# Attention phase: evacuation of the transposed K stacks moved from the Vector to the Scalar engine, with the release accounting of the shared transpose banks split per reader

A Trainium2 kernel in raw Bass, reviewed for correctness before it was run.

## The reference

~~~python
import numpy as np
import jax
import jax.numpy as jnp
def _softmax(x, axis=-1):
    return jax.nn.softmax(x, axis=axis)
def _gelu(x):
    return jax.nn.gelu(x, approximate=True)
def _silu(x):
    return jax.nn.silu(x)
def _sigmoid(x):
    return jax.nn.sigmoid(x)
def _layernorm(x, axis=-1, eps=1e-05):
    m = jnp.mean(x, axis=axis, keepdims=True)
    v = jnp.var(x, axis=axis, keepdims=True)
    return (x - m) / jnp.sqrt(v + eps)
def _scatter_add(tgt, idx, src, axis=0):
    return tgt.at[idx].add(src)
def _segment_sum(src, seg, n):
    return jax.ops.segment_sum(src, seg, n)
kernel_name = 'mk_xattn_ffn_d1_seqx_r4_1bff6b'
def setup_inputs(seed: int=0):
    np.random.seed(seed)
    _w = jnp.asarray
    def _rec_inputs():
        import jax
        import jax.numpy as jnp
        _rk = jax.random.key(seed)
        x = -0.0003929 + 0.9999 * jax.random.normal(jax.random.fold_in(_rk, 1), (4, 512, 512), jnp.float32)
        _lenS = 512 - jax.random.randint(jax.random.fold_in(_rk, 7), (4,), 0, max(1, 512 // 4) + 1, jnp.int32)
        _lenS2 = 512 - jax.random.randint(jax.random.fold_in(_rk, 8), (4,), 0, max(1, 512 // 4) + 1, jnp.int32)
        _ctx_2048P = jax.random.normal(jax.random.fold_in(_rk, 11), (4, 16, 512), jnp.float32)
        _ctx_2048c = jax.random.dirichlet(jax.random.fold_in(_rk, 511), 0.3 * jnp.ones((16,), jnp.float32), (4, 512))
        _ctx_2048t = jnp.einsum('bsk,bkd->bsd', _ctx_2048c, _ctx_2048P)
        _ctx_2048t = _ctx_2048t * jax.lax.rsqrt(jnp.mean(jnp.square(_ctx_2048t)) + 1e-12) * 0.953939
        ctx_2048 = -0.000514642 + 1.00011 * (_ctx_2048t + 0.3 * jax.random.normal(jax.random.fold_in(_rk, 611), (4, 512, 512), jnp.float32))
        return (x, ctx_2048)
    x, ctx_2048 = _rec_inputs()
    def _L0_xattn_setup():
        import jax, jax.numpy as jnp
        import numpy as np
        DIM = 512
        NHEADS = 32
        HEAD_DIM = DIM // NHEADS
        EPS = 1e-06
        def _rmsnorm(t):
            return t * jax.lax.rsqrt(jnp.mean(t * t, axis=-1, keepdims=True) + EPS)
        key = jax.random.key(seed)
        kx, kc, kq, kk, kv = jax.random.split(key, 5)
        x = jax.random.normal(kx, (2, 1024, DIM), dtype=jnp.float32)
        context = jax.random.normal(kc, (2, 128, DIM), dtype=jnp.float32)
        std = 0.02
        Wq = jax.random.normal(kq, (DIM, DIM), dtype=jnp.float32) * std
        Wk = jax.random.normal(kk, (DIM, DIM), dtype=jnp.float32) * std
        Wv = jax.random.normal(kv, (DIM, DIM), dtype=jnp.float32) * std
        return {'x': x, 'context': context, 'Wq': Wq, 'Wk': Wk, 'Wv': Wv}
    _L0_xattn_all = _L0_xattn_setup()
    _L0_xattn_in = {k: v for k, v in _L0_xattn_all.items() if k in ('Wq', 'Wk', 'Wv')}
    del _L0_xattn_all
    def _L0_ffn_setup():
        import jax, jax.numpy as jnp
        import numpy as np
        H = 512
        I = 512
        E_ROUTED = 7
        NS = 1
        TOPK = 2
        TEMP = 1.0
        def _moe_forward(x, Wr, br, gate_bias, Wup, bup, Wgate, bgate, Wdown, bdown, Wsu, bsu, Wsg, bsg, Wsd, bsd):
            B, S, _ = x.shape
            xt = x.reshape(-1, H)
            N = xt.shape[0]
            gate = (xt @ Wr + br) / TEMP
            bias_gate = gate + gate_bias
            _, ids = jax.lax.top_k(bias_gate, TOPK)
            sel_logits = jnp.take_along_axis(gate, ids, axis=-1)
            masked = jnp.full_like(gate, -jnp.inf)
            masked = masked.at[jnp.arange(N)[:, None], ids].set(sel_logits)
            probs = jax.nn.softmax(masked, axis=-1)
            u = jnp.einsum('nh,ehi->eni', xt, Wup) + bup[:, None, :]
            g = jax.nn.silu(jnp.einsum('eni,eij->enj', u, Wgate) + bgate[:, None, :]) * u
            eo = jnp.einsum('enj,ejh->enh', g, Wdown) + bdown[:, None, :]
            out = jnp.einsum('ne,enh->nh', probs, eo)
            su = (xt @ Wsu + bsu).reshape(N, NS, I)
            sg = jax.nn.silu(su @ Wsg + bsg) * su
            so = (sg @ Wsd + bsd).sum(axis=1)
            out = out + so
            return out.reshape(B, S, H)
        key = jax.random.key(seed)
        ks = jax.random.split(key, 20)
        s = lambda fan_in: 1.0 / np.sqrt(fan_in)
        inp = {'x': jax.random.normal(ks[0], (4, 256, H), dtype=jnp.float32), 'Wr': jax.random.normal(ks[1], (H, E_ROUTED), jnp.float32) * s(H), 'br': jax.random.normal(ks[2], (E_ROUTED,), jnp.float32) * s(H), 'gate_bias': jnp.zeros((E_ROUTED,), jnp.float32), 'Wup': jax.random.normal(ks[3], (E_ROUTED, H, I), jnp.float32) * s(H), 'bup': jax.random.normal(ks[4], (E_ROUTED, I), jnp.float32) * s(H), 'Wgate': jax.random.normal(ks[5], (E_ROUTED, I, I), jnp.float32) * s(I), 'bgate': jax.random.normal(ks[6], (E_ROUTED, I), jnp.float32) * s(I), 'Wdown': jax.random.normal(ks[7], (E_ROUTED, I, H), jnp.float32) * s(I), 'bdown': jax.random.normal(ks[8], (E_ROUTED, H), jnp.float32) * s(I), 'Wsu': jax.random.normal(ks[9], (H, NS * I), jnp.float32) * s(H), 'bsu': jax.random.normal(ks[10], (NS * I,), jnp.float32) * s(H), 'Wsg': jax.random.normal(ks[11], (I, I), jnp.float32) * s(I), 'bsg': jax.random.normal(ks[12], (I,), jnp.float32) * s(I), 'Wsd': jax.random.normal(ks[13], (I, H), jnp.float32) * s(I), 'bsd': jax.random.normal(ks[14], (H,), jnp.float32) * s(I)}
        return inp
    _L0_ffn_all = _L0_ffn_setup()
    _L0_ffn_in = {k: v for k, v in _L0_ffn_all.items() if k in ('Wr', 'br', 'gate_bias', 'Wup', 'bup', 'Wgate', 'bgate', 'Wdown', 'bdown', 'Wsu', 'bsu', 'Wsg', 'bsg', 'Wsd', 'bsd')}
    del _L0_ffn_all
    return {'x': x, 'ctx_2048': ctx_2048, 'L0_xattn_Wq': _L0_xattn_in['Wq'], 'L0_xattn_Wk': _L0_xattn_in['Wk'], 'L0_xattn_Wv': _L0_xattn_in['Wv'], 'L0_ffn_Wr': _L0_ffn_in['Wr'], 'L0_ffn_br': _L0_ffn_in['br'], 'L0_ffn_gate_bias': _L0_ffn_in['gate_bias'], 'L0_ffn_Wup': _L0_ffn_in['Wup'], 'L0_ffn_bup': _L0_ffn_in['bup'], 'L0_ffn_Wgate': _L0_ffn_in['Wgate'], 'L0_ffn_bgate': _L0_ffn_in['bgate'], 'L0_ffn_Wdown': _L0_ffn_in['Wdown'], 'L0_ffn_bdown': _L0_ffn_in['bdown'], 'L0_ffn_Wsu': _L0_ffn_in['Wsu'], 'L0_ffn_bsu': _L0_ffn_in['bsu'], 'L0_ffn_Wsg': _L0_ffn_in['Wsg'], 'L0_ffn_bsg': _L0_ffn_in['bsg'], 'L0_ffn_Wsd': _L0_ffn_in['Wsd'], 'L0_ffn_bsd': _L0_ffn_in['bsd']}
def reference(x, ctx_2048, L0_xattn_Wq, L0_xattn_Wk, L0_xattn_Wv, L0_ffn_Wr, L0_ffn_br, L0_ffn_gate_bias, L0_ffn_Wup, L0_ffn_bup, L0_ffn_Wgate, L0_ffn_bgate, L0_ffn_Wdown, L0_ffn_bdown, L0_ffn_Wsu, L0_ffn_bsu, L0_ffn_Wsg, L0_ffn_bsg, L0_ffn_Wsd, L0_ffn_bsd):
    import jax
    import jax.numpy as jnp
    def _L0_xattn_ref(x, context, Wq, Wk, Wv):
        import jax, jax.numpy as jnp
        import numpy as np
        DIM = 512
        NHEADS = 32
        HEAD_DIM = DIM // NHEADS
        EPS = 1e-06
        def _rmsnorm(t):
            return t * jax.lax.rsqrt(jnp.mean(t * t, axis=-1, keepdims=True) + EPS)
        b, n, _ = x.shape
        m = context.shape[1]
        q = x @ Wq.T
        k_raw = context @ Wk.T
        v_raw = context @ Wv.T
        q = q.reshape(b, n, NHEADS, HEAD_DIM).transpose(0, 2, 1, 3)
        kv = jnp.concatenate([k_raw, v_raw], axis=-1)
        kv = kv.reshape(b, m, NHEADS, HEAD_DIM, 2)
        k = kv[..., 0].transpose(0, 2, 1, 3)
        v = kv[..., 1].transpose(0, 2, 1, 3)
        q = _rmsnorm(q)
        k = _rmsnorm(k)
        scale = HEAD_DIM ** (-0.5)
        scores = jnp.einsum('bhnd,bhmd->bhnm', q, k) * scale
        attn = jax.nn.softmax(scores, axis=-1)
        out = jnp.einsum('bhnm,bhmd->bhnd', attn, v)
        return out.transpose(0, 2, 1, 3).reshape(b, n, NHEADS * HEAD_DIM)
    def _L0_ffn_ref(x, Wr, br, gate_bias, Wup, bup, Wgate, bgate, Wdown, bdown, Wsu, bsu, Wsg, bsg, Wsd, bsd):
        import jax, jax.numpy as jnp
        import numpy as np
        H = 512
        I = 512
        E_ROUTED = 7
        NS = 1
        TOPK = 2
        TEMP = 1.0
        def _moe_forward(x, Wr, br, gate_bias, Wup, bup, Wgate, bgate, Wdown, bdown, Wsu, bsu, Wsg, bsg, Wsd, bsd):
            B, S, _ = x.shape
            xt = x.reshape(-1, H)
            N = xt.shape[0]
            gate = (xt @ Wr + br) / TEMP
            bias_gate = gate + gate_bias
            _, ids = jax.lax.top_k(bias_gate, TOPK)
            sel_logits = jnp.take_along_axis(gate, ids, axis=-1)
            masked = jnp.full_like(gate, -jnp.inf)
            masked = masked.at[jnp.arange(N)[:, None], ids].set(sel_logits)
            probs = jax.nn.softmax(masked, axis=-1)
            u = jnp.einsum('nh,ehi->eni', xt, Wup) + bup[:, None, :]
            g = jax.nn.silu(jnp.einsum('eni,eij->enj', u, Wgate) + bgate[:, None, :]) * u
            eo = jnp.einsum('enj,ejh->enh', g, Wdown) + bdown[:, None, :]
            out = jnp.einsum('ne,enh->nh', probs, eo)
            su = (xt @ Wsu + bsu).reshape(N, NS, I)
            sg = jax.nn.silu(su @ Wsg + bsg) * su
            so = (sg @ Wsd + bsd).sum(axis=1)
            out = out + so
            return out.reshape(B, S, H)
        return _moe_forward(x, Wr, br, gate_bias, Wup, bup, Wgate, bgate, Wdown, bdown, Wsu, bsu, Wsg, bsg, Wsd, bsd)
    x = x + _L0_xattn_ref(_layernorm(x, axis=-1), ctx_2048, L0_xattn_Wq, L0_xattn_Wk, L0_xattn_Wv)
    x = x + _L0_ffn_ref(_layernorm(x, axis=-1), L0_ffn_Wr, L0_ffn_br, L0_ffn_gate_bias, L0_ffn_Wup, L0_ffn_bup, L0_ffn_Wgate, L0_ffn_bgate, L0_ffn_Wdown, L0_ffn_bdown, L0_ffn_Wsu, L0_ffn_bsu, L0_ffn_Wsg, L0_ffn_bsg, L0_ffn_Wsd, L0_ffn_bsd)
    return x
_drawn_inputs = setup_inputs
def setup_inputs(seed=0):
    import zlib
    import numpy as np
    out = dict(_drawn_inputs(seed))
    spreads = {'L0_ffn_gate_bias': (0.0, 0.1)}
    factors = {'L0_ffn_bgate': 3.566, 'L0_ffn_bsg': 2.676}
    for name, (base, spread) in spreads.items():
        noise = np.random.default_rng([zlib.crc32(name.encode()), seed]).standard_normal(out[name].shape)
        drawn = base * np.exp(spread * noise) if base else spread * noise
        out[name] = jnp.asarray(drawn.astype(out[name].dtype))
    for name, factor in factors.items():
        out[name] = (out[name] * factor).astype(out[name].dtype)
    return out
~~~

## The kernel before

This version passed the check below.

Parts that the change does not touch are left out, as marked.

~~~python
from contextlib import ExitStack
import concourse.bass as bass
from concourse import mybir
FP32 = mybir.dt.float32
FP32R = mybir.dt.float32r
ALU = mybir.AluOpType
ACT = mybir.ActivationFunctionType
AX = mybir.AxisListType
P = 128
class Tally:
    def __init__(self, sem):
        self.sem, self.const, self.turns = sem, 0, 0
    def next(self, by=1):
        self.const += by
        return self.now()
    def now(self, less=0):
        return self.turns + (self.const - less)
    def past(self, n):
        return not isinstance(self.turns, int) or self.const > n
def moe_layer(nc, x, ctx_t, wq_t, wkv_t, w_all, b_up_gate, b_down, w_router, b_router, gate_bias, xn_dram, y_dram,
              out):
    TOKENS, D = x.shape
    BATCH = ctx_t.shape[0]
    SEQ = TOKENS // BATCH
    CTX = ctx_t.shape[2]
    DC = D // P
    HD = 16
    TILES = TOKENS // P
    BT = SEQ // P
    MT = CTX // P
    GROUPS = DC
    GH = P // HD
    PAIRS = GH // 2
    ER = w_router.shape[2]
    LN_EPS, RMS_EPS = 1e-5, 1e-6
    with ExitStack() as ctx:
        att = ExitStack()
        def sb(name, shape, dt=FP32):
            return ctx.enter_context(nc.sbuf_tensor(name, shape, dt))
        def ps(name, shape):
            return att.enter_context(nc.psum_tensor(name, shape, FP32))
        def sem(name):
            return ctx.enter_context(nc.semaphore(name))
# ... lines 44 to 56 left out
        def asb(name, shape, dt=FP32):
            return att.enter_context(nc.sbuf_tensor(name, shape, dt))
# ... lines 59 to 61 left out
        wkv = w_raw[:, 1:].rearrange("p m c n -> p (m c n)").rearrange("p (c g n) -> p c g n", c=DC, n=2 * P)
        wkv_hi, wkv_lo = (asb(n, [P, DC, GROUPS, 2 * P], FP32R) for n in ("wkv_hi", "wkv_lo"))
        ctx_sb = asb("ctx_sb", [P, DC, CTX])
        ctx_hi, ctx_lo = (asb(n, [P, DC, CTX], FP32R) for n in ("ctx_hi", "ctx_lo"))
# ... lines 66 to 70 left out
        split = asb("split", [P, 2, 2, GH, 4, HD])
        q_stack = asb("q_stack", [P, 2, PAIRS, SEQ], FP32R)
        k_stack = asb("k_stack", [P, 2, PAIRS, CTX], FP32R)
        v_sb = asb("v_sb", [P, 2, MT, GH, 2 * HD])
        probs = asb("probs", [P, 2, 4, SEQ])
# ... lines 76 to 82 left out
        pj = ps("pj", [P, 512])
        tr = ps("tr", [P, 2, 512])
        w_first, w_rest = sem("w_first"), sem("w_rest")
        r_loaded = sem("r_loaded")
        n2_ready = sem("n2_ready")
        n2_stored = [sem("n2_stored0"), sem("n2_stored1")]
        x_first = sem("x_first")
        x_rest = sem("x_rest")
        ctx_loaded = sem("ctx_loaded")
        high_done, wkv_split, ctx_split = sem("high_done"), sem("wkv_split"), sem("ctx_split")
        ones_set = sem("ones_set")
        ident_zero = sem("ident_zero")
        zeros_set, y_filled = sem("zeros_set"), sem("y_filled")
        ident_set = sem("ident_set")
        xn_ready = sem("xn_ready")
        tr_ready = sem("tr_ready")
        tr_free = sem("tr_free")
        pj_ready = sem("pj_ready")
        pj_free = sem("pj_free")
        split_ready = sem("split_ready")
        sc_ready = sem("sc_ready")
        p_ready = sem("p_ready")
        pv_done = sem("pv_done")
        o_ready = sem("o_ready")
        o_evac = sem("o_evac")
        dve_step = sem("dve_step")
        mean_ready = sem("mean_ready")
        power_set = sem("power_set")
# ... lines 111 to 113 left out
        def bcast(v, n):
            return v.rearrange("(a n) -> a n", a=1).to_broadcast([P, n])
        def loop_over_batches(engine, tallies, turn):
            with engine.Fori(1, BATCH) as r:
                before = [t.const for t in tallies]
                per_turn = [TURN[t.sem.name] for t in tallies]
                for t, n in zip(tallies, per_turn):
                    t.turns = (r - 1) * n
                turn(r)
            for t, n, was in zip(tallies, per_turn, before):
                assert t.const - was == n, (t.sem.name, t.const - was)
                t.turns = 0
                t.const += n * (BATCH - 2)
        transposed = BT + 4 * (2 * BT + 2) + 2 * BT
        TURN = {"xn_ready": BT, "n2_ready": BT, "tr_ready": transposed, "tr_free": transposed,
                "pj_ready": 4 * BT, "pj_free": 4 * BT, "split_ready": 4 * BT, "sc_ready": 4 * 16,
                "p_ready": 4 * 16, "pv_done": 4 * 8, "o_ready": 8, "o_evac": 8,
                "dve_step": 8 * 2 + 16 * 5 + 2 * BT + BT,
                "rsqrt_ready": 4 * BT + 1}
        PROJECTIONS = {0: 0, 1: 1, 2: 2, 3: 3}
        SPLITS = {2: 0, 3: 1, 5: 3}
        LATE_SPLITS = {3: 2}
        STACKS = {3: 0, 4: 1, 5: 2, 6: 3}
        ROUTER_STEP = 8 + 7
        @block.gpsimd
        def _(pool):
            nc.gpsimd.memset(ident[:], 0.0).then_inc(ident_zero, 1)
            nc.gpsimd.memset(zeros[:], 0.0).then_inc(zeros_set, 1)
            nc.gpsimd.memset(v_sb[:, :, :, :, HD:], 1.0).then_inc(ones_set, 1)
            pool.wait_ge(ident_zero, 1)
            nc.gpsimd.affine_select(out=ident[:], in_=ident[:], compare_op=ALU.not_equal, fill=1.0, base=0,
                                    pattern=[[-1, P]], channel_multiplier=1).then_inc(ident_set, 1)
            pool.wait_ge(ident_set, 1)
# ... lines 147 to 153 left out
            root(0, 0, BT)
            with pool.Fori(0, GROUPS * BT // 2) as i:
                root(i * 2 + 1, 0)
                root(i * 2 + 2, 1)
            root(GROUPS * BT + 1, 0, TILES - BT)
            per_turn = GROUPS * BT + 1
            with pool.Fori(0, BATCH - 1) as r:
                for n in range(per_turn):
                    at = r * per_turn + (GROUPS * BT + 2 + n)
                    if n < 2 * BT:
                        root(at, n % 2)
                    elif n == 2 * BT:
                        root(at, 2, BT)
                    else:
                        root(at, (n - 1) % 2)
        @block.sync
        def _(sp):
# ... lines 171 to 186 left out
            sp.dma_start(fill, zeros[:].to_broadcast([P, fill.shape[1], D])).then_inc(y_filled, 16)
            sp.wait_ge(wkv_split, GROUPS)
            for m in range(1, 3):
                sp.dma_start(w_raw[:, m], w_all[0, :, m]).then_inc(raw_loaded[m], 16)
            with sp.Fori(1, BATCH) as b:
# ... lines 192 to 194 left out
                for t in range(BT):
                    sp.wait_ge(n2_ready, (b - 1) * BT + (t + 1))
                    sp.dma_start(xn_dram.rearrange("(t p) d -> p t d", p=P)[:, bass.ds((b - 1) * BT + t, 1), :],
                                 xn[:, t % 2:t % 2 + 1, :]).then_inc(n2_stored[t % 2], 16)
            sp.wait_ge(y_filled, 16)
            for par in range(2):
                sp.wait_ge(n2_stored[par], 16 * (TILES - BT) // 2)
        @block.tensor
        def _(pe):
            xn_r, trr, trf = Tally(xn_ready), Tally(tr_ready), Tally(tr_free)
            pjr, spl = Tally(pj_ready), Tally(split_ready)
            scr, pvd, orr = Tally(sc_ready), Tally(pv_done), Tally(o_ready)
            n2r = Tally(n2_ready)
            tallies = [xn_r, trr, pjr, spl, scr, pvd, orr, n2r]
            in_xn_t, in_xt2 = {}, {}
            def transposes(sources, rounded=False):
                trr.next()
                if trr.past(2):
                    pe.wait_ge(tr_free, trr.now(2))
                for i, src in enumerate(sources):
                    at = tr[:, trr.const % 2, i * P:(i + 1) * P]
                    if rounded:
                        last = nc.tensor.transpose(at.bitcast(FP32R), src.bitcast(FP32R), ident_r[:])
                    else:
                        last = nc.tensor.transpose(at, src, ident[:])
                last.then_inc(tr_ready, 1)
            def norm_transposes(t):
                pe.wait_ge(xn_ready, xn_r.next())
                transposes([xn[:, t % 2, c * P:(c + 1) * P] for c in range(DC)])
                in_xn_t[t] = trr.now()
            def project(g, t, batch):
                if batch is not None:
                    pe.wait_ge(ctx_split, batch * BT + (t + 1))
                    pe.wait_ge(tr_free, in_xn_t[t])
                pjr.next()
                if pjr.past(1):
                    pe.wait_ge(pj_free, pjr.now(1))
                for c in range(DC):
                    nc.tensor.matmul(pj[:, 0:P], xn_t[:, c, t * P:(t + 1) * P], wq[:, c, g * P:(g + 1) * P],
                                     start=(c == 0), stop=(c == DC - 1))
                for c in range(DC):
                    for rows, w in ((ctx_hi, wkv_hi), (ctx_hi, wkv_lo), (ctx_lo, wkv_hi)):
                        last = nc.tensor.matmul(pj[:, P:3 * P], rows[:, c, t * P:(t + 1) * P], w[:, c, g, :],
                                                start=(c == 0 and rows is ctx_hi and w is wkv_hi),
                                                stop=(c == DC - 1 and rows is ctx_lo))
                last.then_inc(pj_ready, 1)
            def stack_transposes(t):
                pe.wait_ge(split_ready, spl.next())
                for qk in range(2):
                    rows = split[:, t % 2, qk].rearrange("p h s d -> p (h s d)")
                    transposes([rows[:, i * P:(i + 1) * P] for i in range(PAIRS)], rounded=True)
            def score(par, s):
                g4, mt = divmod(s, MT)
                for a in range(2):
                    scr.next()
                    if scr.past(2):
                        pe.wait_ge(p_ready, scr.now(2))
                    hp = g4 * 2 + a
                    for i in range(2):
                        rows = slice(64 * i, 64 * i + 64)
                        last = nc.tensor.matmul(scores[:, a, i, :], k_stack[rows, par, hp, mt * P:(mt + 1) * P],
                                                q_stack[rows, par, hp, :], start=True, stop=True)
                    last.then_inc(sc_ready, 1)
            def weigh(par, s, behind):
                g4, mt = divmod(s, MT)
                pe.wait_ge(p_ready, scr.now(behind))
                if mt == 0:
                    if orr.past(0):
                        pe.wait_ge(o_evac, orr.now())
                for j in range(4):
                    last = nc.tensor.matmul(o_ps[32 * j:32 * j + 32, :], v_sb[:, par, mt, 4 * g4 + j, :],
                                            probs[:, s % 2, j, :], start=(mt == 0), stop=(mt == MT - 1))
                pvd.next()
                last.then_inc(pv_done, 1)
                if mt == MT - 1:
                    orr.next()
            def out_transposes():
                pe.wait_ge(o_evac, orr.now())
                transposes([o_sb[:, t * P:(t + 1) * P] for t in range(BT)])
            def norm2_transposes(i):
                pe.wait_ge(n2_ready, n2r.next())
                transposes([xn[:, i % 2, c * P:(c + 1) * P] for c in range(DC)])
                in_xt2[i] = trr.now()
            def gates(i):
                trr.next()
                pe.wait_ge(tr_free, trr.now(2))
                pe.wait_ge(tr_free, in_xt2[i])
                for c in range(DC):
                    last = nc.tensor.matmul(tr[:, trr.const % 2, 0:ER], xt2[:, i % 2, c, :], wr[:, c, :],
                                            start=(c == 0), stop=(c == DC - 1))
                last.then_inc(tr_ready, 1)
            def unit(k, batch, first=False, last=False, ln2=None):
                par, nxt = k % 2, (k + 1) % GROUPS
                new_batch = k == GROUPS - 1 and not last
                for s in range(8):
                    if s == 0:
                        pe.wait_ge(tr_free, trr.now())
                    score(par, s)
                    if new_batch and s == 0:
                        norm_transposes(0)
                        norm_transposes(1)
                    if not last and s in STACKS:
                        stack_transposes(STACKS[s])
                    if first and s == 0:
                        pe.wait_ge(wkv_split, 2)
                    if not last and s in PROJECTIONS:
                        project(nxt, PROJECTIONS[s], batch + 1 if new_batch else None)
                    if s:
                        weigh(par, s - 1, 2)
                    elif not first:
                        weigh(1 - par, 7, 2)
                    if new_batch and s + 2 < BT:
                        norm_transposes(s + 2)
                    if s == 6 or (s == 2 and not first):
                        out_transposes()
                    i = 8 * k + s - ROUTER_STEP
                    if ln2 is not None and 0 <= i < BT:
                        norm2_transposes(i)
                    if ln2 is not None and 0 < i <= BT:
                        gates(i - 1)
            pe.wait_ge(ident_set, 2)
            pe.wait_ge(ones_set, 1)
# ... lines 317 to 329 left out
            pe.wait_ge(w_rest, 32)
            unit(0, 0, first=True)
            pe.wait_ge(wkv_split, GROUPS)
            unit(1, 0)
            unit(2, 0)
            pe.wait_ge(r_loaded, 48)
            def turn(r):
                unit(3, r - 1)
                for k in range(3):
                    unit(k, r, ln2=r - 1)
            loop_over_batches(pe, tallies, turn)
            unit(3, BATCH - 1, last=True)
            weigh(1, 7, 0)
            out_transposes()
        @block.scalar
        def _(act):
            scr, steps = Tally(sc_ready), Tally(pv_done)
            def group_out():
                act.wait_ge(pv_done, steps.now())
                nc.scalar.copy(o_sb[:], o_ps[:]).then_inc(o_evac, 1)
            def unit(first=False):
                for s in range(8):
                    for a in range(2):
                        act.wait_ge(sc_ready, scr.next())
                        if a == 0 and steps.past(1):
                            act.wait_ge(pv_done, steps.now(1))
                        nc.scalar.activation(probs[:, s % 2, 2 * a:2 * a + 2, :], scores[:, a], ACT.Exp,
                                             scale=float(HD) ** 0.5).then_inc(p_ready, 1)
                    if s == 4 or (s == 0 and not first):
                        group_out()
                    steps.next()
            act.wait_ge(w_first, 32)
            nc.scalar.copy(wkv_hi[:, :, 0], wkv[:, :, 0]).then_inc(high_done, 1)
            act.wait_ge(ctx_loaded, 16)
            nc.scalar.copy(ctx_hi[:], ctx_sb[:]).then_inc(high_done, 1)
            act.wait_ge(w_rest, 32)
            for g in range(1, GROUPS):
                nc.scalar.copy(wkv_hi[:, :, g], wkv[:, :, g]).then_inc(high_done, 1)
            for k in range(3):
                unit(first=(k == 0))
            def turn(r):
                for _ in range(4):
                    unit()
            loop_over_batches(act, [scr, steps], turn)
            unit()
            group_out()
        @block.vector
        def _(dve):
            trr, pjr, step = Tally(tr_ready), Tally(pj_ready), Tally(dve_step)
            rsq = Tally(rsqrt_ready)
            tallies = [trr, pjr, step, rsq]
            def done(ins):
                ins.then_inc(dve_step, 1)
                dve.wait_ge(dve_step, step.next())
            def root():
                dve.wait_ge(rsqrt_ready, rsq.next())
            def stat(t):
                done(nc.vector.bn_stats(stats[:], x_sb[:, t, :]))
                done(nc.vector.bn_aggr(mv[:, t, :], stats[:]))
            def wkv_low(g):
                dve.wait_ge(high_done, g + 1 if g == 0 else g + 2)
                nc.vector.tensor_tensor(wkv_lo[:, :, g], wkv[:, :, g], wkv_hi[:, :, g].bitcast(FP32), ALU.subtract)\
                  .then_inc(wkv_split, 1)
# ... lines 393 to 401 left out
            def ask_deviations(tiles):
                n = tiles.stop - tiles.start
                nc.vector.tensor_scalar(mean_sq[:, 0, 0:n], mv[:, tiles, 1], LN_EPS, None, ALU.add)\
                  .then_inc(mean_ready, 1)
            def deviations(tiles):
                root()
                done(nc.vector.tensor_copy(rstd[:, tiles], rsqrt[:, 0, 0:tiles.stop - tiles.start]))
            def norm(batch, t):
                tile = batch * BT + t
                nc.vector.tensor_scalar(xn[:, t % 2, :], x_sb[:, tile, :], mv[:, tile, 0:1], rstd[:, tile:tile + 1]
                                        if isinstance(tile, int) else rstd[:, bass.ds(tile, 1)],
                                        ALU.subtract, ALU.mult).then_inc(xn_ready, 1)
            def evacuate(dst):
                dve.wait_ge(tr_ready, trr.next())
                src = tr[:, trr.const % 2, :].rearrange("p (a b) -> p a b", b=P)
                nc.vector.tensor_copy(dst, src).then_inc(tr_free, 1)
            def norm_out(t):
                evacuate(xn_t[:, :, t * P:(t + 1) * P])
            def project_out(par, t):
                dve.wait_ge(pj_ready, pjr.next())
                done(nc.vector.tensor_copy(raw[:, t % 2], pj[:, 0:2 * P].rearrange("p (h d) -> p h d", d=HD)))
                done(nc.vector.tensor_tensor(sq[:], raw[:, t % 2], raw[:, t % 2], ALU.mult))
                sums = mean_sq[:, t % 2]
                done(nc.vector.tensor_reduce(sums, sq[:], axis=AX.X, op=ALU.add))
                nc.vector.tensor_scalar(sums, sums, HD * RMS_EPS, None, ALU.add).then_inc(mean_ready, 1)
                nc.vector.tensor_copy(v_sb[:, par, t, :, 0:HD], pj[:, 2 * P:3 * P].rearrange(
                    "p (h d) -> p h d", d=HD)).then_inc(pj_free, 1)
# ... lines 429 to 434 left out
                q_in = qn[:, t % 2, 0:GH, :].unsqueeze(2).to_broadcast(twice)
                k_in = qn[:, t % 2, GH:, :].unsqueeze(2).to_broadcast(twice)
                nc.vector.tensor_copy(q[:, :, 0:2, :].bitcast(FP32R), q_in)
                done(nc.vector.tensor_copy(k[:, :, 0:4:2, :].bitcast(FP32R), k_in))
                nc.vector.tensor_tensor(q[:, :, 2:4, :].bitcast(FP32R), q_in, q[:, :, 0:2, :], ALU.subtract)
                nc.vector.tensor_tensor(k[:, :, 1:4:2, :].bitcast(FP32R), k_in, k[:, :, 0:4:2, :], ALU.subtract)\
                  .then_inc(split_ready, 1)
            def stacks_out(par, t):
                evacuate(q_stack[:, par, :, t * P:(t + 1) * P])
                evacuate(k_stack[:, par, :, t * P:(t + 1) * P])
            def finalize(batch, g, g4):
                dve.wait_ge(tr_ready, trr.next())
                o_t = tr[:, trr.const % 2, :].rearrange("p (t h d) -> p t h d", t=BT, d=2 * HD)
                done(nc.vector.reciprocal(rec[:], o_t[:, :, :, HD]))
                nc.vector.tensor_tensor(o_n[:], o_t[:, :, :, 0:HD],
                                        rec[:].unsqueeze(3).to_broadcast([P, BT, 4, HD]), ALU.mult)\
                  .then_inc(tr_free, 1)
                dve.wait_ge(tr_free, trr.now())
                cols = g * P + g4 * 4 * HD
                xs = x_sb[:, bass.ds(batch * BT, BT), cols:cols + 4 * HD]
                done(nc.vector.tensor_tensor(xs, xs, o_n[:].rearrange("p t h d -> p t (h d)"), ALU.add))
            def second_norm(k, s, batch):
                if k == 0 and s == 7:
                    for t in range(BT):
                        done(nc.vector.bn_stats(stats[:], x_sb[:, bass.ds(batch * BT + t, 1), :]
                                                .rearrange("p a d -> p (a d)")))
                        dve.sem_inc(passed)
                        done(nc.vector.bn_aggr(mv2[:, t, :], stats[:]))
                if k == 0 and s == 7:
                    nc.vector.tensor_scalar(mean_sq[:, 2, 0:BT], mv2[:, :, 1], LN_EPS, None, ALU.add)\
                      .then_inc(mean_ready, 1)
                if k == 1 and s == 1:
                    root()
                    for t in range(2):
                        norm2(batch, t)
                t = 8 * k + s - ROUTER_STEP
                if 0 <= t < BT:
                    evacuate(xt2[:, t % 2])
                    if t + 2 < BT:
                        dve.wait_ge(n2_stored[t % 2], batch * (16 * BT // 2) + 16)
# ... lines 475 to 477 left out
            def norm2(batch, t):
                nc.vector.tensor_scalar(xn[:, t % 2, :], x_sb[:, bass.ds(batch * BT + t, 1), :]
                                        .rearrange("p a d -> p (a d)"), mv2[:, t, 0:1], rsqrt[:, 2, t:t + 1],
                                        ALU.subtract, ALU.mult).then_inc(n2_ready, 1)
            def gates_out(batch, t):
                dve.wait_ge(tr_ready, trr.next())
                nc.vector.tensor_tensor(gate[:, bass.ds(batch * BT + t, 1), :],
                                        tr[:, trr.const % 2, 0:ER].unsqueeze(1), brt[:].unsqueeze(1), ALU.add)\
                  .then_inc(tr_free, 1)
            def unit(k, batch, first=False, last=False, between=None, ln2=None):
                par = k % 2
                new_batch = k == GROUPS - 1 and not last
                before = (batch, k - 1) if k else (batch - 1, GROUPS - 1)
                for s in range(8):
                    if new_batch and s == 0:
                        if not isinstance(batch, int):
                            for par2 in range(2):
                                dve.wait_ge(n2_stored[par2], batch * (16 * BT // 2))
                        norm(batch + 1, 0)
                        norm(batch + 1, 1)
                    if new_batch and s == 0:
                        split_context(batch + 1, 0)
                        for t in range(2):
                            norm_out(t)
                            norm(batch + 1, t + 2)
                    if not last and s in STACKS:
                        stacks_out(1 - par, STACKS[s])
                    if not last and s in SPLITS:
                        split_out(SPLITS[s])
                    if new_batch and s + 1 < BT:
                        split_context(batch + 1, s + 1)
                    if not last and s in PROJECTIONS:
                        project_out(1 - par, PROJECTIONS[s])
                    if new_batch and s + 2 < BT:
                        norm_out(s + 2)
                    if s == 2 and not first:
                        finalize(*before, 1)
                    if s == 6:
                        finalize(batch, k, 0)
                    if not last and s in LATE_SPLITS:
                        split_out(LATE_SPLITS[s])
                    if ln2 is not None:
                        second_norm(k, s, ln2)
                    if between:
                        between(s)
# ... lines 523 to 553 left out
            STATS = [{2: 1, 7: 2}, {0: 1, 1: 1, 2: 1, 7: 2}, {0: 1, 1: 1, 2: 2}]
# ... lines 555 to 567 left out
            for k in range(3):
                unit(k, 0, first=(k == 0), between=lambda s: behind(k, s))
            assert seen[0] == TILES
            def turn(r):
                unit(3, r - 1)
                for k in range(3):
                    unit(k, r, ln2=r - 1)
            loop_over_batches(dve, tallies, turn)
            unit(3, BATCH - 1, last=True)
            finalize(BATCH - 1, GROUPS - 1, 1)
        att.close()
        TS = 2 * P
        NS = TOKENS // TS
        NA = 5
        NB = NS - NA
        MOST = 2 * TOKENS // TS + ER
        COLS = 2 * (MOST + NB)
        PART = (2 * TILES + 2 * NB) // 2
        RUNS = [(0, PART), (PART, 2 * TILES), (2 * TILES + 2 * NA, 3 * TILES)]
# ... lines 587 to 601 left out
        prob = sb("prob", [P, 2, TILES])
        before = sb("before", [P, P])
        ones = sb("ones", [P, P])
        prefix = sb("prefix", [P, TILES + 1, ER])
# ... lines 606 to 618 left out
        RING = 3 * DC
        def two_banks(name):
            return ctx.enter_context(nc.psum_tensor(name, [P, 2, 2, TS], FP32))
# ... lines 622 to 641 left out
        block2 = ctx.enter_context(nc.Block())
        def routed(engine, head, tile, first_tile=None):
            engine.wait_ge(start_ready, 1)
            def start_of(e):
                at = start_i[0:1, e:e + 1] if isinstance(e, int) else start_i[0:1, bass.ds(e, 1)]
                return engine.value_load(at, min_val=0, max_val=MOST)
            def expert(j, par, nth, first, end):
                head(j, par, nth, first + NA)
                if first_tile is not None:
                    first_tile(j, first + NA, par)
                    first = first + 1
                with engine.Fori(first, end) as i:
                    tile(i + NA, par)
            with engine.Fori(0, ER // 2) as pair:
# ... lines 656 to 659 left out
            expert(ER, 1, ER // 2, s0, s1)
            return s1
        @block2.sync
        def _(sp):
# ... lines 664 to 675 left out
            for t in range(TILES - BT, TILES):
                sp.wait_ge(n2_ready, t + 1)
                sp.dma_start(xn_dram.rearrange("(t p) d -> p t d", p=P)[:, t, :], y_sb[:, t % 2, :])\
                  .then_inc(n2_stored[t % 2], 16)
# ... lines 680 to 682 left out
            load_weights(2)
            def head(j, par, nth, first):
                sp.wait_ge(y_done, first * 2)
                load_biases(j + 1, 1 - par)
                if not isinstance(j, int):
                    sp.wait_ge(lo_done, j * 3 + 6)
                    load_weights(j + 2)
# ... lines 690 to 695 left out
            for t in range(TILES):
                sp.wait_ge(added, 2 * t + 2 if t < TILES - 2 else 2 * TILES + (t - (TILES - 3)))
                sp.dma_start(out.rearrange("(t p) d -> p t d", p=P)[:, t, :], x_sb[:, t, :]).then_inc(out_stored, 16)
            sp.wait_ge(out_stored, 16 * TILES)
        @block2.gpsimd
        def _(pool):
            def rows(n):
                pool.wait_ge(xt_ready, 2 * n)
                for h in range(2):
                    pool.dma_start(xg[:, h, :], xn_dram.rearrange("(t p) d -> p t d", p=P)[:, 2 * n + h, :])\
                        .then_inc(xg_loaded, 16)
            def gather(n):
# ... lines 708 to 712 left out
                for h in range(2):
                    nc.gpsimd.indirect_dma_start(
                        out=xg[:, h, :], out_offset=None, in_=xn_dram,
                        in_offset=bass.IndirectOffsetOnAxis(ap=index[:, h:h + 1].bitcast(mybir.dt.uint32), axis=0),
                        ).then_inc(xg_loaded, 16)
# ... lines 718 to 749 left out
        def _(pe):
            def norm_transposes(t):
                pe.wait_ge(n2_ready, TILES - BT + t + 1)
                if t >= 2:
                    pe.wait_ge(t2_done, t - 1)
# ... lines 755 to 759 left out
                last.then_inc(t2_ready, 1)
            def gates(t):
                pe.wait_ge(t2_done, t + 1)
                place = (s_sb, g_sb)[t % 2]
# ... lines 764 to 766 left out
                last.then_inc(gate_part, 1)
            def three(out_ps, stat, mov, first, last):
                for a, b in ((0, 0), (0, 1), (1, 0)):
                    ins = nc.tensor.matmul(out_ps, stat[a], mov[b], start=(first and a + b == 0),
# ... lines 771 to 796 left out
            def table_part(w):
# ... lines 798 to 803 left out
                if w == 0:
                    pe.wait_ge(window_read, w + 2)
            def tile(n, par, ahead=None, behind_up=None, late_x=False, more=True):
                w = w_sb[:, par]
                known = isinstance(n, int)
# ... lines 809 to 867 left out
            tile(4, 0, ahead=lambda: table_part(1), late_x=True)
            def head(j, par, nth, first):
                pe.wait_ge(lo_done, j * 3 + 3)
                pe.sem_inc(passed)
# ... lines 872 to 875 left out
        @block2.scalar
        def _(act):
            def split(j, par, m):
                act.wait_ge(raw_loaded[m], j * 16 + 16)
                nc.scalar.activation(w_sb[:, par, 0, m], w_raw[:, m], ACT.Copy).then_inc(hi_done, 1)
            def x_high(n):
                for b in range(2):
                    act.wait_ge(xt_ready, n * 2 + (b + 1))
                    nc.scalar.activation(x_hi[:, 2 * b:2 * b + 2, :], xt_ps[:, b], ACT.Copy).then_inc(xh_done, 1)
            def tile(n, par, more=True, during_z=None, during_y=None, late_x=False):
                for b in range(2):
                    act.wait_ge(u_ready, n * 2 + (b + 1))
                    for a in range(2):
                        c = 2 * b + a
# ... lines 890 to 896 left out
                for b in range(2):
                    act.wait_ge(z_ready, n * 2 + (b + 1))
                    if not isinstance(n, int) or n:
                        act.wait_ge(g_done, n * 4)
                    for a in range(2):
                        c = 2 * b + a
# ... lines 903 to 910 left out
            def choice_exp():
                act.wait_ge(sel_ready, 1)
                nc.scalar.activation(prob[:], prob[:], ACT.Exp).then_inc(exp_ready, 1)
            split(0, 0, 0)
            x_high(0)
            split(0, 0, 1)
            split(0, 0, 2)
            act.wait_ge(b_loaded[0], 32)
            tile(0, 0)
            tile(1, 0, during_z=choice_exp, during_y=splits(1, 1, [0]))
            tile(2, 0, during_y=splits(1, 1, [1, 2]))
            tile(3, 0)
            tile(4, 0, late_x=True)
            def head(j, par, nth, first):
                act.wait_ge(b_loaded[par], nth * 32 + 32)
            def first_tile(j, n, par):
                def one():
                    act.wait_ge(y_ready, n * 2)
                    split(j + 1, 1 - par, 0)
                tile(n, par, during_z=one, during_y=splits(j + 1, 1 - par, [1, 2]))
            total = routed(act, head, tile, first_tile)
            act.wait_ge(b_loaded[0], 32 * (ER // 2 + 2))
            for jj in range(NB):
                tile(total + (NA + jj), 0, more=jj < NB - 1)
        @block2.vector
        def _(dve):
            steps = [0]
            def done(ins):
                steps[0] += 1
                ins.then_inc(dve2, 1)
                dve.wait_ge(dve2, steps[0])
            def split(j, par, m):
                dve.wait_ge(hi_done, j * 3 + (m + 1))
# ... lines 944 to 954 left out
            for t in range(BT):
                done(nc.vector.bn_stats(stats[:], x_sb[:, last_batch + t, :]))
                done(nc.vector.bn_aggr(mv2[:, t, :], stats[:]))
            nc.vector.tensor_scalar(mean_sq[:, 0, 0:BT], mv2[:, :, 1], LN_EPS, None, ALU.add).then_inc(var_ready, 1)
            split(0, 0, 0)
            x_low(0)
            dve.wait_ge(rstd_ready, 1)
            def norm(t):
                nc.vector.tensor_scalar(y_sb[:, t % 2, :], x_sb[:, last_batch + t, :], mv2[:, t, 0:1],
                                        rsqrt[:, 0, t:t + 1], ALU.subtract, ALU.mult).then_inc(n2_ready, 1)
            norm(0)
            norm(1)
# ... lines 967 to 1061 left out
            def table_out(w):
# ... lines 1063 to 1066 left out
                else:
                    nc.vector.tensor_tensor(table[:], table_f[:], part, ALU.add).then_inc(window_read, 1)
                    dve.wait_ge(window_read, w + 2)
                    nc.vector.memset(top[:, 0:1], 0.0).then_inc(table_ready, 1)
            def tile(n, par, more=True, x_tile=None, before_x=None, during_z=None, during_y=None, late_x=False,
                     last=False):
                bias = b_ug[:, par, 0]
# ... lines 1074 to 1125 left out
            tile(4, 0, x_tile=8, during_z=splits(1, 1, [1]), during_y=splits(1, 1, [2]), late_x=True)
            def head(j, par, nth, first):
                dve.wait_ge(b_loaded[par], nth * 32 + 32)
                dve.sem_inc(passed)
# ... lines 1130 to 1148 left out
def kernel(**inputs):
# ... lines 1150 to 1177 left out
    args = [nc.dram_tensor(k, v.shape, mybir.dt.from_np(v.dtype), kind="ExternalInput").ap()
            for k, v in arrays.items()]
    n = arrays["x"].shape[0]
    args.append(nc.dram_tensor("xn_dram", (n, d), FP32, kind="Internal").ap())
    args.append(nc.dram_tensor("y_dram", (2 * n + 2 * P * f["Wr"].shape[1], d), FP32, kind="Internal").ap())
    out = nc.dram_tensor("out", arrays["x"].shape, FP32, kind="ExternalOutput").ap()
# ... lines 1184 to 1187 left out
~~~

## The change

The Vector engine evacuates every transposed tile in the attention phase. The change gives the K half of each stack to the Scalar engine, which copies it from PSUM into `k_stack` between its exponentials. Releases of the two `tr` banks are now counted per reader, with `tr_free` for the Vector engine and a new `k_free` for the Scalar engine. TensorE remembers who reads each use of a bank, and `bank_order` lets the Scalar engine follow the same sequence of uses.

~~~diff
--- before.py
+++ after.py
@@ -96,8 +96,9 @@
         ident_set = sem("ident_set")
         xn_ready = sem("xn_ready")
         tr_ready = sem("tr_ready")
         tr_free = sem("tr_free")
+        k_free = sem("k_free")
         pj_ready = sem("pj_ready")
         pj_free = sem("pj_free")
         split_ready = sem("split_ready")
         sc_ready = sem("sc_ready")
@@ -124,17 +125,23 @@
                 assert t.const - was == n, (t.sem.name, t.const - was)
                 t.turns = 0
                 t.const += n * (BATCH - 2)
         transposed = BT + 4 * (2 * BT + 2) + 2 * BT
-        TURN = {"xn_ready": BT, "n2_ready": BT, "tr_ready": transposed, "tr_free": transposed,
+        k_stacks = 4 * BT
+        TURN = {"xn_ready": BT, "n2_ready": BT, "tr_ready": transposed, "tr_free": transposed - k_stacks, "k_free": k_stacks,
                 "pj_ready": 4 * BT, "pj_free": 4 * BT, "split_ready": 4 * BT, "sc_ready": 4 * 16,
                 "p_ready": 4 * 16, "pv_done": 4 * 8, "o_ready": 8, "o_evac": 8,
                 "dve_step": 8 * 2 + 16 * 5 + 2 * BT + BT,
                 "rsqrt_ready": 4 * BT + 1}
         PROJECTIONS = {0: 0, 1: 1, 2: 2, 3: 3}
         SPLITS = {2: 0, 3: 1, 5: 3}
         LATE_SPLITS = {3: 2}
         STACKS = {3: 0, 4: 1, 5: 2, 6: 3}
+        def bank_order(k, s, first=False, last=False, ln2=None):
+            new_batch, i = k == GROUPS - 1 and not last, 8 * k + s - ROUTER_STEP
+            return (["x", "x"] * (new_batch and s == 0) + ["q", "k"] * (not last and s in STACKS)
+                    + ["x"] * (new_batch and s + 2 < BT) + ["out"] * (s == 6 or (s == 2 and not first))
+                    + ["x2"] * (ln2 is not None and 0 <= i < BT) + ["gates"] * (ln2 is not None and 0 < i <= BT))
         ROUTER_STEP = 8 + 7
         @block.gpsimd
         def _(pool):
             nc.gpsimd.memset(ident[:], 0.0).then_inc(ident_zero, 1)
@@ -200,18 +207,24 @@
             for par in range(2):
                 sp.wait_ge(n2_stored[par], 16 * (TILES - BT) // 2)
         @block.tensor
         def _(pe):
-            xn_r, trr, trf = Tally(xn_ready), Tally(tr_ready), Tally(tr_free)
+            xn_r, trr, trf, kf = Tally(xn_ready), Tally(tr_ready), Tally(tr_free), Tally(k_free)
             pjr, spl = Tally(pj_ready), Tally(split_ready)
             scr, pvd, orr = Tally(sc_ready), Tally(pv_done), Tally(o_ready)
             n2r = Tally(n2_ready)
-            tallies = [xn_r, trr, pjr, spl, scr, pvd, orr, n2r]
+            tallies = [xn_r, trr, trf, kf, pjr, spl, scr, pvd, orr, n2r]
+            readers = []
             in_xn_t, in_xt2 = {}, {}
-            def transposes(sources, rounded=False):
+            def take_bank(reader):
+                if len(readers) >= 2:
+                    before = readers[-2]
+                    pe.wait_ge(before.sem, before.now(int(readers[-1] is before)))
+                readers.append(reader)
+                reader.next()
                 trr.next()
-                if trr.past(2):
-                    pe.wait_ge(tr_free, trr.now(2))
+            def transposes(sources, rounded=False, reader=None):
+                take_bank(reader or trf)
                 for i, src in enumerate(sources):
                     at = tr[:, trr.const % 2, i * P:(i + 1) * P]
                     if rounded:
                         last = nc.tensor.transpose(at.bitcast(FP32R), src.bitcast(FP32R), ident_r[:])
@@ -220,9 +233,9 @@
                 last.then_inc(tr_ready, 1)
             def norm_transposes(t):
                 pe.wait_ge(xn_ready, xn_r.next())
                 transposes([xn[:, t % 2, c * P:(c + 1) * P] for c in range(DC)])
-                in_xn_t[t] = trr.now()
+                in_xn_t[t] = trf.now()
             def project(g, t, batch):
                 if batch is not None:
                     pe.wait_ge(ctx_split, batch * BT + (t + 1))
                     pe.wait_ge(tr_free, in_xn_t[t])
@@ -241,9 +254,10 @@
             def stack_transposes(t):
                 pe.wait_ge(split_ready, spl.next())
                 for qk in range(2):
                     rows = split[:, t % 2, qk].rearrange("p h s d -> p (h s d)")
-                    transposes([rows[:, i * P:(i + 1) * P] for i in range(PAIRS)], rounded=True)
+                    transposes([rows[:, i * P:(i + 1) * P] for i in range(PAIRS)], rounded=True,
+                               reader=kf if qk else trf)
             def score(par, s):
                 g4, mt = divmod(s, MT)
                 for a in range(2):
                     scr.next()
@@ -273,12 +287,11 @@
                 transposes([o_sb[:, t * P:(t + 1) * P] for t in range(BT)])
             def norm2_transposes(i):
                 pe.wait_ge(n2_ready, n2r.next())
                 transposes([xn[:, i % 2, c * P:(c + 1) * P] for c in range(DC)])
-                in_xt2[i] = trr.now()
+                in_xt2[i] = trf.now()
             def gates(i):
-                trr.next()
-                pe.wait_ge(tr_free, trr.now(2))
+                take_bank(trf)
                 pe.wait_ge(tr_free, in_xt2[i])
                 for c in range(DC):
                     last = nc.tensor.matmul(tr[:, trr.const % 2, 0:ER], xt2[:, i % 2, c, :], wr[:, c, :],
                                             start=(c == 0), stop=(c == DC - 1))
@@ -287,9 +300,10 @@
                 par, nxt = k % 2, (k + 1) % GROUPS
                 new_batch = k == GROUPS - 1 and not last
                 for s in range(8):
                     if s == 0:
-                        pe.wait_ge(tr_free, trr.now())
+                        pe.wait_ge(tr_free, trf.now())
+                        pe.wait_ge(k_free, kf.now())
                     score(par, s)
                     if new_batch and s == 0:
                         norm_transposes(0)
                         norm_transposes(1)
@@ -342,20 +356,28 @@
             weigh(1, 7, 0)
             out_transposes()
         @block.scalar
         def _(act):
-            scr, steps = Tally(sc_ready), Tally(pv_done)
+            scr, steps, trr = Tally(sc_ready), Tally(pv_done), Tally(tr_ready)
             def group_out():
                 act.wait_ge(pv_done, steps.now())
                 nc.scalar.copy(o_sb[:], o_ps[:]).then_inc(o_evac, 1)
-            def unit(first=False):
+            def k_stack_out(par, t):
+                act.wait_ge(tr_ready, trr.now())
+                src = tr[:, trr.const % 2, :].rearrange("p (a b) -> p a b", b=P)
+                nc.scalar.copy(k_stack[:, par, :, t * P:(t + 1) * P], src).then_inc(k_free, 1)
+            def unit(k, first=False, last=False, ln2=None):
                 for s in range(8):
                     for a in range(2):
                         act.wait_ge(sc_ready, scr.next())
                         if a == 0 and steps.past(1):
                             act.wait_ge(pv_done, steps.now(1))
                         nc.scalar.activation(probs[:, s % 2, 2 * a:2 * a + 2, :], scores[:, a], ACT.Exp,
                                              scale=float(HD) ** 0.5).then_inc(p_ready, 1)
+                    for what in bank_order(k, s, first, last, ln2):
+                        trr.next()
+                        if what == "k":
+                            k_stack_out(1 - k % 2, STACKS[s])
                     if s == 4 or (s == 0 and not first):
                         group_out()
                     steps.next()
             act.wait_ge(w_first, 32)
@@ -364,21 +386,26 @@
             nc.scalar.copy(ctx_hi[:], ctx_sb[:]).then_inc(high_done, 1)
             act.wait_ge(w_rest, 32)
             for g in range(1, GROUPS):
                 nc.scalar.copy(wkv_hi[:, :, g], wkv[:, :, g]).then_inc(high_done, 1)
+            trr.next(BT)
+            for t in range(BT):
+                trr.next(2)
+                k_stack_out(0, t)
             for k in range(3):
-                unit(first=(k == 0))
+                unit(k, first=(k == 0))
             def turn(r):
-                for _ in range(4):
-                    unit()
-            loop_over_batches(act, [scr, steps], turn)
-            unit()
+                unit(3)
+                for k in range(3):
+                    unit(k, ln2=r - 1)
+            loop_over_batches(act, [scr, steps, trr], turn)
+            unit(3, last=True)
             group_out()
         @block.vector
         def _(dve):
-            trr, pjr, step = Tally(tr_ready), Tally(pj_ready), Tally(dve_step)
+            trr, trf, pjr, step = Tally(tr_ready), Tally(tr_free), Tally(pj_ready), Tally(dve_step)
             rsq = Tally(rsqrt_ready)
-            tallies = [trr, pjr, step, rsq]
+            tallies = [trr, trf, pjr, step, rsq]
             def done(ins):
                 ins.then_inc(dve_step, 1)
                 dve.wait_ge(dve_step, step.next())
             def root():
@@ -414,8 +441,9 @@
             def evacuate(dst):
                 dve.wait_ge(tr_ready, trr.next())
                 src = tr[:, trr.const % 2, :].rearrange("p (a b) -> p a b", b=P)
                 nc.vector.tensor_copy(dst, src).then_inc(tr_free, 1)
+                trf.next()
             def norm_out(t):
                 evacuate(xn_t[:, :, t * P:(t + 1) * P])
             def project_out(par, t):
                 dve.wait_ge(pj_ready, pjr.next())
@@ -440,17 +468,17 @@
                 nc.vector.tensor_tensor(k[:, :, 1:4:2, :].bitcast(FP32R), k_in, k[:, :, 0:4:2, :], ALU.subtract)\
                   .then_inc(split_ready, 1)
             def stacks_out(par, t):
                 evacuate(q_stack[:, par, :, t * P:(t + 1) * P])
-                evacuate(k_stack[:, par, :, t * P:(t + 1) * P])
+                trr.next()
             def finalize(batch, g, g4):
                 dve.wait_ge(tr_ready, trr.next())
                 o_t = tr[:, trr.const % 2, :].rearrange("p (t h d) -> p t h d", t=BT, d=2 * HD)
                 done(nc.vector.reciprocal(rec[:], o_t[:, :, :, HD]))
                 nc.vector.tensor_tensor(o_n[:], o_t[:, :, :, 0:HD],
                                         rec[:].unsqueeze(3).to_broadcast([P, BT, 4, HD]), ALU.mult)\
                   .then_inc(tr_free, 1)
-                dve.wait_ge(tr_free, trr.now())
+                dve.wait_ge(tr_free, trf.next())
                 cols = g * P + g4 * 4 * HD
                 xs = x_sb[:, bass.ds(batch * BT, BT), cols:cols + 4 * HD]
                 done(nc.vector.tensor_tensor(xs, xs, o_n[:].rearrange("p t h d -> p t (h d)"), ALU.add))
             def second_norm(k, s, batch):
@@ -483,8 +511,9 @@
                 dve.wait_ge(tr_ready, trr.next())
                 nc.vector.tensor_tensor(gate[:, bass.ds(batch * BT + t, 1), :],
                                         tr[:, trr.const % 2, 0:ER].unsqueeze(1), brt[:].unsqueeze(1), ALU.add)\
                   .then_inc(tr_free, 1)
+                trf.next()
             def unit(k, batch, first=False, last=False, between=None, ln2=None):
                 par = k % 2
                 new_batch = k == GROUPS - 1 and not last
                 before = (batch, k - 1) if k else (batch - 1, GROUPS - 1)
~~~

## The check

The check is the build for the chip, then a run in the instruction-level simulator with its race detector on. The run must end, and the outputs must be finite and agree with the reference within bounds. The ways it can end:

A. it passes
B. a data race: two accesses to the same memory (SBUF, PSUM or DRAM) that nothing orders, a PSUM bank conflict among them
C. a semaphore race: a wait that different increments can meet, or an increment or clear that is not ordered with a wait and can change what the wait sees
D. deadlock or hang: instructions wait on each other for ever, whether the build finds the cycle, the simulator stops, or the run times out
E. NaN or inf turns up in an output or on the way
F. wrong values: finite, but they differ from the reference by more than the check allows
G. a read of memory that was never written or still holds another tile's data, or an access out of bounds
H. the build refuses the kernel: no space, an operand or instruction that the hardware rules do not allow, or a check of the builder such as low-precision accumulation
I. the chip stops the program with an error

## The review, before the run

Sizes: BT = 4, MT = 4, GROUPS = 4, BATCH = 4, PAIRS = 4.

**Reuse of the `tr` banks.** TensorE writes them, and DVE or ACT reads them. `take_bank` looks at `readers[-2]`, the previous user of the same bank, and waits for `before.now(int(readers[-1] is before))`.
- After `[trf, trf]` this is one less than the DVE count. After `[trf, kf]` or `[kf, trf]` it is the full count of the older reader. All are the exact use.
- The list is built at trace time, so the first takes in the loop must suit both entries. `unit(2, 0)` and `unit(2, r, ln2=r-1)` both end with q, k, out at s = 6, because the last `gates` is at s = 3. The tail is `[kf, trf]` either way.

**Counts per turn.**
- `tr_ready` is 4 + 4·10 + 8 = 52, which is even, so `const % 2` keeps its parity.
- `k_free` is 4·4 = 16. `tr_free` is 4 x + 16 q + 8 out + 4 x2 + 4 gates = 36 = 52 − 16.
- DVE advances `trf` in `evacuate`, `finalize` and `gates_out`, also 36. The ACT walk over `bank_order` gives 4 + 32 + 8 + 4 + 4 = 52. The assertion in `loop_over_batches` enforces these.
- `k_free` in total is 4 + 12 + 3·16 = 64, which equals the wait opening the last unit.

**Order seen by ACT.** TensorE issues x,x; q,k; x; out; x2; gates within a step, and `bank_order` lists the same. In the prologue, ACT's first K use is number 6 (bank 0), right if four norm transposes precede all stacks. Those TensorE lines are not shown.

**`k_stack`.** `score` reads it after `pe.wait_ge(k_free, kf.now())` at s = 0. ACT overwrites the other parity only after `tr_ready` of a transpose issued behind the old scores. PE matmuls complete in program order (Trainium skill, "TensorE: Matmul & The Clock Gate").

**`split`, the least trusted place.** DVE used to wait for the K transposes too; `stacks_out` now waits only for q and skips K with `trr.next()`. Something else must keep `split_out(t+2)` from overwriting the K half being transposed.
- `split_out(2)`, late in s = 3, follows `project_out(.., 3)`. TensorE issues `project` 3 after stack 0 in that step, so `pj_ready` orders it.
- `split_out(3)` at s = 5 follows the q wait of stack 2, issued after K of stack 1.
- `split_out(0)` at s = 2 follows the earlier q wait of stack 3. `split_out(1)` at s = 3 follows the earlier `finalize`, or in the first unit its first `pj_ready`.
- The hidden prologue must keep such an order. It would break if all projections came before the stacks and `split_out(2)` directly followed `stacks_out(0, 0)`. This is the remaining risk.

**Deadlock.** At step s, ACT waits for K after its two exponentials and before `group_out`.
- TensorE reaches those transposes needing only exponentials of step s−1, `split_ready` from earlier DVE steps, and an older bank release.
- K at s = 4 needs `k_free` from ACT's step 3. `weigh(3)` follows it, then ACT's `group_out` at s = 4, then TensorE's `o_evac` wait at s = 5. There is no cycle.
- In the prologue ACT first finishes its `wkv_hi` copies, which wait only for loads.

**PSUM collisions.** q and K occupy consecutive uses and therefore different banks, so DVE and ACT may read together. The skill page "PSUM — Partial Sum Buffer" reports collisions only on one bank and quadrant.

**Semaphores.** `tr_free` is incremented only by DVE, `k_free` only by ACT and `tr_ready` only by TensorE. `in_xn_t` and `in_xt2` now hold `trf` counts, matching the semaphore they are waited on with.

**Operands and numerics.** Source and destination are both [128, 4, 128]. ACT writes an FP32R tile from FP32, as its `wkv_hi` copies already do. The values were rounded in `split`, so rounding again changes nothing.

**Reads of unwritten memory.** All four K blocks are copied before the unit that scores them.

Chances: A 86%, B 6%, C 1%, D 3%, E 0.5%, F 1.5%, G 0.5%, H 1%, I 0.5%.

Forecast: A

## The result

The version passed the check.

## Which parts matter

Each of these was run through the same check:

- the change without its part at lines 245 to 291 (from `transposes([rows[:, i * P:(i + 1) * P] for i in range(PAIRS)], rounded`) of the kernel before: was refused by the build ("AssertionError: ('tr_free', 48) /   line 1212, in kernel: moe_layer(nc, *args, out) /   line 209, in moe_layer: @block.tensor")

## Why

The result is a pass, so the question is what orders each risky place. The ordering arguments come from the code. One run with a part left out bears on the counts.

**Per-turn counts.** With GROUPS = BT = 4, TensorE takes a `tr` bank 4 + 16 + 16 + 8 + 4 + 4 = 52 times per turn: x, q, K, out, x2 and gates. DVE reads 36 of these and ACT reads the 16 K uses, so `"tr_free": transposed - k_stacks, "k_free": k_stacks` is right.

The run without the part at lines 245 to 291 shows what guards this. There the K transposes fall back to `trf` and `gates` advances only `trr`, so `trf` counts 4 + 32 + 8 + 4 = 48. The build stopped with "AssertionError: ('tr_free', 48)". That part is needed, and the assertion in `loop_over_batches` catches a wrong total.

**Order within a turn.** The assertion does not see order. ACT finds its bank from `trr.const % 2` while walking `bank_order`, whose list must match TensorE's issue order. It does: x,x, then q,k, then x, out, x2, gates. Had "out" stood before "q", "k" at s = 6, the total would still be 52. ACT would then wait for one use too many and copy the other bank into `k_stack` (not run).

**Releasing a bank.** `before.now(int(readers[-1] is before))` gives the count of the use two back. After K then q, as from step 3 to step 4, it is the full `k_free` count. Always subtracting one would let TensorE overwrite a K block that ACT had not yet copied (not run). The recorded list also fits both entries to the loop, because `unit(2, 0)` and `unit(2, r, ln2=r - 1)` both end with q, K, out.

**Waits on `tr_free`.** It now rises by 36 per turn, so every value waited for must be a `trf` count. `in_xn_t[t] = trf.now()`, `in_xt2[i] = trf.now()` and `dve.wait_ge(tr_free, trf.next())` were all converted. A leftover `trr.now()` in `finalize`, with `trf.next()` kept as a separate statement, would make DVE wait for a count that only its own later instructions could supply (not run).

**`k_stack`.** TensorE reads it after `pe.wait_ge(k_free, kf.now())`. At s = 0 that count includes every K copy of the previous unit. Without this wait, `tr_free` alone would no longer cover K; `score` would then rest on the `k_free` waits in `take_bank` and on ACT's program order through `p_ready` (not run).

**`split`.** DVE no longer waits for the K transposes before refilling this buffer, but later waits imply them.
- `split_out(2)` follows the `pj_ready` of projection 3, which TensorE issues after stack 0.
- `split_out(3)` follows the q wait of stack 2, which is issued after K of stack 1.
- `split_out(0)` follows the q wait of stack 3, issued after K of stack 2.
- `split_out(1)` follows a `finalize`, or in the first unit the first `pj_ready`.

Moving `split_out(2)` ahead of `project_out` in step 3 would remove the first of these orders, unless the hidden start of `split_out` supplies one (not run).

**What stays open.** The prologue lines of TensorE and DVE and the start of `split_out` are not printed. That they are ordered is supported only by the pass. No run shows that the race detector would catch each slip above, or that the change saves time.

## On a chip

The pass does not settle behaviour under real engine timing, where DVE and ACT can now read the two halves of `tr` at once. The Trainium skill, "PSUM — Partial Sum Buffer", says overlapping accesses are clean on different banks and an error on one bank and quadrant. The code supports this with `tr = ps("tr", [P, 2, 512])`, whose halves are 2 KiB each; no run on a chip is shown.

## The review in hindsight

The forecast was right. The deciding step was to ask what DVE's dropped K wait had been protecting besides the `tr` bank. The review found the `split` buffer and named, for each of its four refills, a later wait that still covers the K transposes. It kept the unprinted prologue as the remaining risk, which was fair.

The count work also held. Its figure of 36 for `tr_free` and its reliance on the assertion agree with the left-out run, where the same sum without the split of K and without `gates` gives the reported 48.

One statement holds for the Tally counts and no further: "The assertion in `loop_over_batches` enforces these." The assertion compares Tally counts kept at trace time with `TURN`. ACT's list is `[scr, steps, trr]`, so its actual `k_free` increments are never counted. On DVE the increment and `trf.next()` are separate statements in `evacuate` and `gates_out`. Those two sides agree because the code pairs them, not because the assertion checks it.

## What to carry to other kernels

When one reader of a shared buffer moves to another engine, split the release counts per reader and convert every wait to the count of the semaphore it names. An assertion on totals per turn can catch uses credited to the wrong reader or to none, as the left-out run shows, but a check of totals cannot see order. Compare the two engines' sequences step by step as well. Then list what the old reader's wait protected besides the buffer itself, and find, ahead of each reuse, a wait that still covers the item, or add one.
